# A change to a kernel

A Trainium2 kernel in Tile for eight cores. Each change is traced through the code before it is run; then its result is given, and at the end why.

## The inputs

From the reference program:

~~~python
kernel_name = 'mk_xattn_ffn_d1_seqx_r4_6b7252'
~~~

The reference program's inputs, by name, type and shape, before any split over the cores:

~~~text
x: bfloat16 [2, 512, 1024]
ctx_4096: bfloat16 [2, 1024, 1024]
L0_xattn_x1_scale: bfloat16 [1]
L0_xattn_x1_zp: bfloat16 [1]
L0_xattn_x2_scale: bfloat16 [1]
L0_xattn_x2_zp: bfloat16 [1]
L0_ffn_gate_w: bfloat16 [8, 1024]
L0_ffn_base_w: bfloat16 [1024, 1024]
L0_ffn_base_b: bfloat16 [1024]
L0_ffn_lora_A: bfloat16 [8, 16, 1024]
L0_ffn_lora_B: bfloat16 [8, 1024, 16]
~~~

## The kernel

This version passes the check below.

~~~python
from concourse import bass, mybir
from concourse.libnrt import PhysicalAddress, get_dma_mask_from_physical, logical_to_physical_core_id
from concourse.masks import make_identity
F32 = mybir.dt.float32
BF16 = mybir.dt.bfloat16
F16 = mybir.dt.float16
ALU = mybir.AluOpType
AF = mybir.ActivationFunctionType
ET = mybir.EngineType
P = 128
D = 1024
E = 8
R = 16
EPS = 1e-5
OFF = 1024.0
HALF = 512
def input_shard_spec():
    return {
        "x": ("core_a", ("core_b", "hbm"), None),
        "ctx_4096": ("core_a", None, None),
    }
def _phys(logical, arm):
    return logical_to_physical_core_id(logical % 128, arm.node_id_4, trn_type="TRN2")
def kernel(tc, ins, outs):
    nc = tc.nc
    out = outs[0][:, :, :].flatten_outer_dims()
    x = ins["x"][:, :, :].flatten_outer_dims()
    ctx = ins["ctx_4096"][:, :, :].flatten_outer_dims()
    W = ins["L0_ffn_base_w"][:, :]
    Bv = ins["L0_ffn_base_b"]
    A = ins["L0_ffn_lora_A"][:, :, :].flatten_outer_dims()
    LB, G = ins["L0_ffn_lora_B"][:, :, :], ins["L0_ffn_gate_w"][:, :]
    sc = [ins[f"L0_xattn_{n}"] for n in ("x1_scale", "x1_zp", "x2_scale", "x2_zp")]
    v, s, g, pe, sy = nc.vector, nc.scalar, nc.gpsimd, nc.tensor, nc.sync
    with (
        tc.sbuf_pool(name="const", bufs=1) as cp,
        tc.sbuf_pool(name="work", bufs=1) as wp,
        tc.psum_pool(name="pst", bufs=3) as pst,
        tc.psum_pool(name="psm", bufs=1) as psm,
    ):
        def col(nm, n=1, dt=F32):
            return cp.tile([P, n], dt, name=nm)
        ev = [wp.tile([P, 8, 512], BF16, name=f"ev{h}") for h in range(2)]
        res = [wp.tile([P, 8, 512], BF16, name=f"res{h}") for h in range(2)]
        mine = [wp.tile([P, 512], BF16, name=f"mine{h}") for h in range(2)]
        with (
            tc.manual_schedule(),
            tc.collective(
                replica_groups=[list(range(8))],
                shared_outs=[ev[0][:], ev[1][:], res[0][:], res[1][:]],
                sems=6,
            ) as cc,
        ):
            scal = col("scal", 4, BF16)
            xt = wp.tile([P, D], BF16, name="xt")
            cv = ctx.rearrange("(h p j) n -> p h j n", h=2, j=4)
            ct = [wp.tile([P, 2, D], BF16, name=f"ct{c}") for c in range(4)]
            wsh = wp.tile([P, D], BF16, name="wsh")
            at = wp.tile([P, D], BF16, name="at")
            gt = wp.tile([E, D], BF16, name="gt")
            bvt = wp.tile([1, D], BF16, name="bvt")
            lbt = wp.tile([64, E, 256], BF16, name="lbt")
            for h in range(2):
                sy.dma_start(xt[:, h * HALF : (h + 1) * HALF], x[:, h * HALF : (h + 1) * HALF])
            for i in (2, 3, 0, 1):
                s.dma_start(scal[:, i : i + 1], sc[i][:].rearrange("(a b) -> a b", b=1).broadcast_to([P, 1]))
            for j in range(2):
                sy.dma_start(ct[0][:, j], cv[:, 0, j, :])
            sy.dma_start(ct[1][:], cv[:, 0, 2:4, :])
            pid = nc.sync.partition_id()
            Wv = W.rearrange("(h r q) d -> h r q d", h=2, q=64)
            for h in range(2):
                sy.dma_start(
                    wsh[h * 64 : (h + 1) * 64, :],
                    Wv[h, bass.ds(pid, 1)].rearrange("r q d -> (r q) d"),
                )
            sy.dma_start(ct[2][:], cv[:, 1, 0:2, :])
            sy.dma_start(at[:], A)
            sy.dma_start(gt[:], G)
            sy.dma_start(ct[3][:], cv[:, 1, 2:4, :])
            sy.dma_start(lbt[:], LB.rearrange("e (p j) r -> p e (j r)", j=16))
            sy.dma_start(bvt[:], Bv[:].rearrange("(a b) -> a b", a=1))
            zt = cp.tile([P, HALF], BF16, name="zt")
            v.memset(zt[:], 0.0)
            nhalf = col("nhalf")
            v.memset(nhalf[:], -0.5)
            onesc = col("onesc", 1, F16)
            v.memset(onesc[:], 1.0)
            onesr = cp.tile([1, P], BF16, name="onesr")
            v.memset(onesr[:], 1.0)
            warm = col("warm")
            s.activation(warm[:], nhalf[:], AF.Sigmoid)
            idh = cp.tile([P, P], F16, name="idh")
            make_identity(nc, idh[:])
            idb = cp.tile([P, P], BF16, name="idb")
            v.tensor_copy(idb[:], idh[:])
            o = [psm.tile([P, HALF], F32, name=f"o{h}") for h in range(2)]
            def keep_warm(n):
                for _ in range(n):
                    pe.matmul(o[1][:], zt[:, 0:P], zt[:], start=True, stop=True)
            keep_warm(11)
            st1 = cp.tile([P, 2, 6], F32, name="st1")
            for h in range(2):
                v.bn_stats(st1[:, h, :], xt[:, h * HALF : (h + 1) * HALF])
            mv1 = col("mv1", 2)
            v.bn_aggr(mv1[:], st1[:])
            ve1 = col("ve1")
            g.tensor_scalar(ve1[:], mv1[:, 1:2], 1.0, EPS, op0=ALU.mult, op1=ALU.add)
            rstd1 = col("rstd1")
            g.tensor_tensor(rstd1[:], ve1[:], nhalf[:], op=ALU.pow)
            sf = col("sf", 4)
            v.tensor_copy(sf[:], scal[:])
            rs = col("rs", 4)
            v.reciprocal(rs[:], sf[:])
            zo = col("zo", 4)
            v.tensor_scalar(zo[:], sf[:], OFF, None, op0=ALU.add)
            rs1, z1o, rs2, z2o = rs[:, 0:1], zo[:, 1:2], rs[:, 2:3], zo[:, 3:4]
            q2 = [wp.tile([P, 2, D], F16, name=f"q2_{c}") for c in range(4)]
            def p1(eng, b):
                o_, i_ = q2[b // 2][:, b % 2], ct[b // 2][:, b % 2]
                if eng is s:
                    s.activation(o_, i_, AF.Identity, scale=rs2, bias=z2o)
                else:
                    eng.tensor_scalar(o_, i_, rs2, z2o, op0=ALU.mult, op1=ALU.add)
            y = [psm.tile([P, HALF], F32, name=f"y{h}") for h in range(2)]
            q1 = wp.tile([P, D], F16, name="q1")
            q1T = wp.tile([P, 2, 4, P], F16, name="q1T")
            def p2(b):
                o_ = q2[b // 2][:, b % 2]
                v.tensor_scalar(o_, o_, OFF, OFF + 255.0, op0=ALU.max, op1=ALU.min)
            def mm1(b):
                for h in range(2):
                    pe.matmul(
                        y[h][:],
                        q1T[:, b // 4, b % 4, :],
                        q2[b // 2][:, b % 2, h * HALF : (h + 1) * HALF],
                        start=False,
                        stop=b == 7,
                    )
            p1(s, 0)
            a1 = col("a1")
            v.tensor_mul(a1[:], rstd1[:], rs1)
            nb1 = col("nb1")
            v.tensor_scalar(nb1[:], mv1[:, 0:1], a1[:], z1o, op0=ALU.mult, op1=ALU.subtract)
            nz1 = col("nz1")
            g.tensor_scalar(nz1[:], z1o, -1.0, 0.0, op0=ALU.mult, op1=ALU.add)
            p1(g, 1)
            cs = col("cs")
            g.tensor_mul(cs[:], sf[:, 0:1], sf[:, 2:3])
            rcs = col("rcs")
            g.tensor_mul(rcs[:], rs1, rs2)
            hib = col("hib", 1, BF16)
            g.tensor_copy(hib[:], rcs[:])
            hif = col("hif")
            g.tensor_copy(hif[:], hib[:])
            lof = col("lof")
            g.tensor_sub(lof[:], rcs[:], hif[:])
            Lhi = cp.tile([P, P], BF16, name="Lhi")
            g.tensor_scalar(Lhi[:], idb[:], hif[:], 0.0, op0=ALU.mult, op1=ALU.add)
            Llo = cp.tile([P, P], BF16, name="Llo")
            g.tensor_scalar(Llo[:], idb[:], lof[:], 0.0, op0=ALU.mult, op1=ALU.add)
            ncz = col("ncz")
            g.tensor_mul(ncz[:], cs[:], z2o)
            p1(g, 4)
            Rhi = cp.tile([1, P], BF16, name="Rhi")
            g.tensor_scalar(Rhi[:], onesr[:], hif[0:1], 0.0, op0=ALU.mult, op1=ALU.add)
            Rlo = cp.tile([1, P], BF16, name="Rlo")
            g.tensor_scalar(Rlo[:], onesr[:], lof[0:1], 0.0, op0=ALU.mult, op1=ALU.add)
            ecs = col("ecs")
            g.tensor_mul(ecs[:], rcs[:], rcs[:])
            g.tensor_scalar(ecs[:], ecs[:], EPS, 0.0, op0=ALU.mult, op1=ALU.add)
            tpq = []
            for h in range(2):
                sl = slice(h * HALF, (h + 1) * HALF)
                v.tensor_scalar(q1[:, sl], xt[:, sl], a1[:], nb1[:], op0=ALU.mult, op1=ALU.subtract)
                v.tensor_scalar(q1[:, sl], q1[:, sl], OFF, OFF + 255.0, op0=ALU.max, op1=ALU.min)
                tp = pst.tile([P, 4, P], F16, name="tp")
                for j in range(4):
                    pe.transpose(tp[:, j, :], q1[:, bass.ds(h * HALF + j, P, step=4)], idh[:])
                tpq.append(tp)
            p2(0)
            v.tensor_scalar(q1T[:, 0], tpq[0][:], z1o, None, op0=ALU.subtract)
            s.activation(q1T[:, 1], tpq[1][:], AF.Identity, bias=nz1[:])
            for h in range(2):
                sl = slice(h * HALF, (h + 1) * HALF)
                pe.matmul(y[h][:], Lhi[:], xt[:, sl], start=True, stop=False)
                pe.matmul(y[h][:], Llo[:], xt[:, sl], start=False, stop=False)
            p2(1)
            mm1(0)
            mm1(1)
            tpw = pst.tile([P, 8, P], BF16, name="tp")
            for k in range(8):
                pe.transpose(tpw[:, k, :], wsh[:, k * P : (k + 1) * P], idb[:])
            sh = wp.tile([P, 2, 8, 64], BF16, name="sh")
            p1(v, 2)
            p2(2)
            p1(s, 3)
            for h in range(2):
                s.copy(sh[:, h], tpw[:, :, h * 64 : (h + 1) * 64])
            rsum = psm.tile([P, 1], F32, name="sm")
            for k in range(8):
                pe.matmul(rsum[:], q1T[:, k // 4, k % 4, :], onesc[:], start=k == 0, stop=k == 7)
            mm1(2)
            p2(3)
            mm1(3)
            for h in range(2):
                inc = cc.remote_dma_broadcast_einops(
                    ev[h][:],
                    sh[:, h].rearrange("p k q -> p (k q)"),
                    remote_sem=cc.sems[h],
                    repeat="R p f -> S p R f",
                )
                cc.wait_inc(cc.sems[h], inc, acquire=[ev[h][:]])
            tpa = pst.tile([P, 8, P], BF16, name="tp")
            for k in range(8):
                pe.transpose(tpa[:, k, :], at[:, k * P : (k + 1) * P], idb[:])
            tpg = pst.tile([P, 8, E], BF16, name="tp")
            for k in range(8):
                pe.transpose(tpg[:, k, :], gt[:, k * P : (k + 1) * P], idb[0:E, 0:E])
            AT = wp.tile([P, 8, P + E], BF16, name="AT")
            s.copy(AT[:, :, 0:P], tpa[:])
            s.copy(AT[:, :, P:], tpg[:])
            p1(g, 6)
            p1(v, 5)
            p2(4)
            mm1(4)
            p2(5)
            mm1(5)
            p1(v, 7)
            p2(7)
            p2(6)
            mm1(6)
            mm1(7)
            lb2 = wp.tile([64, 16, E, R], BF16, name="lb2")
            g.tensor_copy(
                lb2[:].rearrange("p j e r -> p e j r"),
                lbt[:].rearrange("p e (j r) -> p e j r", r=R),
            )
            junk = wp.tile([P, HALF], BF16, name="junk")
            ss = col("ss", 2)
            v.tensor_scalar(junk[:], y[0][:], 1.0, None, op0=ALU.mult, op1=ALU.add, accum_out=ss[:, 0:1])
            junk2 = wp.tile([P, HALF], BF16, name="junk2")
            s.activation(junk2[:], y[1][:], AF.Identity, accum_out=ss[:, 1:2])
            nmean = col("nmean")
            v.tensor_scalar(nmean[:], ss[:, 0:1], ss[:, 1:2], -1.0 / D, op0=ALU.add, op1=ALU.mult)
            xn = wp.tile([P, D], BF16, name="xn")
            v.tensor_scalar(xn[:, 0:HALF], y[0][:], nmean[:], None, op0=ALU.add)
            s.activation(xn[:, HALF:], y[1][:], AF.Identity, bias=nmean[:])
            xnT = wp.tile([P, 8, P], BF16, name="xnT")
            keep_warm(5)
            for h in range(2):
                tp = pst.tile([P, 4, P], BF16, name="tp")
                for k in range(4):
                    pe.transpose(tp[:, k, :], xn[:, (h * 4 + k) * P : (h * 4 + k + 1) * P], idb[:])
                v.tensor_copy(xnT[:, h * 4 : h * 4 + 4], tp[:])
                keep_warm(2 - h)
            vv = col("vv", 2)
            for h in range(2):
                s.activation(junk2[:], y[h][:], AF.Square, bias=nmean[:], accum_out=vv[:, h : h + 1])
            vs = col("vs")
            g.tensor_add(vs[:], vv[:, 0:1], vv[:, 1:2])
            g.tensor_scalar(vs[:], vs[:], 1.0 / D, ecs[:], op0=ALU.mult, op1=ALU.add)
            rstd = col("rstd")
            g.tensor_tensor(rstd[:], vs[:], nhalf[:], op=ALU.pow)
            rstd2 = col("rstd2")
            g.tensor_scalar(rstd2[:], rstd[:], 2.0, 0.0, op0=ALU.mult, op1=ALU.add)
            corr = col("corr")
            v.tensor_mul(corr[:], rsum[:], ncz[:])
            ncorr = col("ncorr")
            g.tensor_scalar(ncorr[:], corr[:], -1.0, 0.0, op0=ALU.mult, op1=ALU.add)
            lg = psm.tile([P, P + E], F32, name="sm")
            for k in range(8):
                pe.matmul(lg[:], xnT[:, k, :], AT[:, k, :], start=k == 0, stop=k == 7)
            def mm2(h):
                evv = ev[h][:].rearrange("p r (k q) -> p k r q", q=64)
                for k in range(8):
                    pe.matmul(o[h][:], xnT[:, k, :], evv[:, k], start=k == 0, stop=False)
            top = col("top", 8)
            v.max(top[:], lg[:, P:])
            tsum = col("tsum")
            v.tensor_scalar(tsum[:], top[:, 0:1], top[:, 1:2], -1.0, op0=ALU.add, op1=ALU.mult)
            nb = col("nb")
            v.tensor_mul(nb[:], tsum[:], rstd[:])
            sg = col("sg", E)
            s.activation(sg[:], lg[:, P:], AF.Sigmoid, scale=rstd2[:], bias=nb[:])
            BT = wp.tile([P, D], BF16, name="BT")
            tpb = pst.tile([P, 16, 64], BF16, name="tp")
            for j in range(16):
                pe.transpose(tpb[:, j, :], lb2[:, j].rearrange("p e r -> p (e r)"), idb[0:64, 0:64])
            s.copy(BT[:].rearrange("q (p j) -> q j p", j=16), tpb[:])
            for h in range(2):
                sl = slice(h * HALF, (h + 1) * HALF)
                pe.matmul(y[h][:], Rhi[:], bvt[:, sl], start=False, stop=False, skip_group_check=True)
                pe.matmul(y[h][:], Rlo[:], bvt[:, sl], start=False, stop=True, skip_group_check=True)
            x2b = wp.tile([P, D], F32, name="x2b")
            for h in range(2):
                sl = slice(h * HALF, (h + 1) * HALF)
                s.activation(x2b[:, sl], y[h][:], AF.Identity, scale=cs[:], bias=ncorr[:])
            mm2(0)
            wm = col("wm", E)
            v.scalar_tensor_tensor(wm[:], lg[:, P:], top[:, 1:2], sg[:], op0=ALU.is_ge, op1=ALU.mult)
            wl = cp.tile([P, E, R], BF16, name="wl")
            v.scalar_tensor_tensor(
                wl[:],
                lg[:, 0:P].rearrange("p (e r) -> p e r", r=R),
                2.0,
                wm[:].unsqueeze(2).broadcast_to([P, E, R]),
                op0=ALU.mult,
                op1=ALU.mult,
            )
            tpl = pst.tile([P, P], BF16, name="tp")
            pe.transpose(tpl[:], wl[:].rearrange("p e r -> p (e r)"), idb[:])
            wlT = cp.tile([P, P], BF16, name="wlT")
            v.tensor_copy(wlT[:], tpl[:])
            pe.matmul(o[0][:], wlT[:], BT[:, 0:HALF], start=False, stop=True)
            v.scalar_tensor_tensor(mine[0][:], o[0][:], rstd[:], x2b[:, 0:HALF], op0=ALU.mult, op1=ALU.add)
            mm2(1)
            pe.matmul(o[1][:], wlT[:], BT[:, HALF:], start=False, stop=True)
            v.scalar_tensor_tensor(mine[1][:], o[1][:], rstd[:], x2b[:, HALF:], op0=ALU.mult, op1=ALU.add)
            outv = out.rearrange("(r p) f -> p r f", p=P)
            for arm in tc.SwitchCoreId([ET.Pool, ET.SP]):
                me = arm.logical % 8
                base = arm.logical - me
                if me:
                    dst = _phys(base, arm)
                    mask = get_dma_mask_from_physical(arm.pa.phys, dst)
                    pa = PhysicalAddress.from_phys(dst)
                    for h in range(2):
                        cc.remote_dma(
                            res[h][:, me, :],
                            mine[h][:],
                            remote_sem=cc.sems[2 + 2 * h + (me >= 4)],
                            pid=pa.pnc,
                            routing_id=pa.rid,
                            dma_engine_mask=mask,
                        )
                else:
                    incs = [0, 0]
                    for r in range(1, 8):
                        m = get_dma_mask_from_physical(_phys(base + r, arm), arm.pa.phys)
                        incs[r >= 4] += m.bit_count()
                    for h in range(2):
                        sy.dma_start(outv[:, 0, h * HALF : (h + 1) * HALF], mine[h][:])
                        cc.wait_inc(cc.sems[2 + 2 * h], incs[0], acquire=[res[h][:, 1:4]])
                        sy.dma_start(outv[:, 1:4, h * HALF : (h + 1) * HALF], res[h][:, 1:4])
                    for h in range(2):
                        cc.wait_inc(cc.sems[3 + 2 * h], incs[1], acquire=[res[h][:, 4:8]])
                        sy.dma_start(outv[:, 4:8, h * HALF : (h + 1) * HALF], res[h][:, 4:8])
~~~

## The check

Each version is built for the chip and then run in the instruction-level simulator with its race detector on. The run must end, and the outputs must be finite and agree with the reference within bounds. A version can fail by a data race, a semaphore race, a deadlock, NaN or inf, wrong values, a read of memory that it has not written, or a refusal by the build. The simulator fills memory that was never written with NaN and refuses most reads of bytes that still belong to an earlier tile. Tile gives a tile its slot at its first write; tiles of one tag take their slots in the order in which the code first writes them, while other ready work may be reordered; a deadlock over slots is found when the kernel is built.

## Change 1, to the kernel above

~~~diff
--- before.py
+++ after.py
@@ -14,6 +14,7 @@
 EPS = 1e-5
 OFF = 1024.0
 HALF = 512
+WA = 64 + R + 1
 def input_shard_spec():
     return {
         "x": ("core_a", ("core_b", "hbm"), None),
@@ -28,7 +29,7 @@
     ctx = ins["ctx_4096"][:, :, :].flatten_outer_dims()
     W = ins["L0_ffn_base_w"][:, :]
     Bv = ins["L0_ffn_base_b"]
-    A = ins["L0_ffn_lora_A"][:, :, :].flatten_outer_dims()
+    A = ins["L0_ffn_lora_A"][:, :, :]
     LB, G = ins["L0_ffn_lora_B"][:, :, :], ins["L0_ffn_gate_w"][:, :]
     sc = [ins[f"L0_xattn_{n}"] for n in ("x1_scale", "x1_zp", "x2_scale", "x2_zp")]
     v, s, g, pe, sy = nc.vector, nc.scalar, nc.gpsimd, nc.tensor, nc.sync
@@ -40,7 +41,7 @@
     ):
         def col(nm, n=1, dt=F32):
             return cp.tile([P, n], dt, name=nm)
-        ev = [wp.tile([P, 8, 512], BF16, name=f"ev{h}") for h in range(2)]
+        ev = [wp.tile([P, 8, 8, n], BF16, name=f"ev{h}") for h, n in enumerate((WA, 64))]
         res = [wp.tile([P, 8, 512], BF16, name=f"res{h}") for h in range(2)]
         mine = [wp.tile([P, 512], BF16, name=f"mine{h}") for h in range(2)]
         with (
@@ -55,29 +56,28 @@
             xt = wp.tile([P, D], BF16, name="xt")
             cv = ctx.rearrange("(h p j) n -> p h j n", h=2, j=4)
             ct = [wp.tile([P, 2, D], BF16, name=f"ct{c}") for c in range(4)]
-            wsh = wp.tile([P, D], BF16, name="wsh")
-            at = wp.tile([P, D], BF16, name="at")
-            gt = wp.tile([E, D], BF16, name="gt")
+            ws = [wp.tile([n, D], BF16, name=f"ws{h}") for h, n in enumerate((WA, 64))]
             bvt = wp.tile([1, D], BF16, name="bvt")
             lbt = wp.tile([64, E, 256], BF16, name="lbt")
+            def load_scal(eng, i):
+                eng.dma_start(scal[:, i : i + 1], sc[i][:].rearrange("(a b) -> a b", b=1).broadcast_to([P, 1]))
             for h in range(2):
                 sy.dma_start(xt[:, h * HALF : (h + 1) * HALF], x[:, h * HALF : (h + 1) * HALF])
-            for i in (2, 3, 0, 1):
-                s.dma_start(scal[:, i : i + 1], sc[i][:].rearrange("(a b) -> a b", b=1).broadcast_to([P, 1]))
+            for i in (2, 3):
+                load_scal(s, i)
+            for i in (0, 1):
+                load_scal(g, i)
             for j in range(2):
                 sy.dma_start(ct[0][:, j], cv[:, 0, j, :])
             sy.dma_start(ct[1][:], cv[:, 0, 2:4, :])
             pid = nc.sync.partition_id()
             Wv = W.rearrange("(h r q) d -> h r q d", h=2, q=64)
             for h in range(2):
-                sy.dma_start(
-                    wsh[h * 64 : (h + 1) * 64, :],
-                    Wv[h, bass.ds(pid, 1)].rearrange("r q d -> (r q) d"),
-                )
-            sy.dma_start(ct[2][:], cv[:, 1, 0:2, :])
-            sy.dma_start(at[:], A)
-            sy.dma_start(gt[:], G)
-            sy.dma_start(ct[3][:], cv[:, 1, 2:4, :])
+                sy.dma_start(ws[h][0:64, :], Wv[h, bass.ds(pid, 1)].rearrange("r q d -> (r q) d"))
+            sy.dma_start(ws[0][64 : 64 + R, :], A[bass.ds(pid, 1)].rearrange("e r d -> (e r) d"))
+            sy.dma_start(ws[0][64 + R :, :], G[bass.ds(pid, 1), :])
+            for c in (2, 3):
+                sy.dma_start(ct[c][:], cv[:, 1, (c - 2) * 2 : (c - 2) * 2 + 2, :])
             sy.dma_start(lbt[:], LB.rearrange("e (p j) r -> p e (j r)", j=16))
             sy.dma_start(bvt[:], Bv[:].rearrange("(a b) -> a b", a=1))
             zt = cp.tile([P, HALF], BF16, name="zt")
@@ -93,7 +93,6 @@
             idh = cp.tile([P, P], F16, name="idh")
             make_identity(nc, idh[:])
             idb = cp.tile([P, P], BF16, name="idb")
-            v.tensor_copy(idb[:], idh[:])
             o = [psm.tile([P, HALF], F32, name=f"o{h}") for h in range(2)]
             def keep_warm(n):
                 for _ in range(n):
@@ -104,10 +103,9 @@
                 v.bn_stats(st1[:, h, :], xt[:, h * HALF : (h + 1) * HALF])
             mv1 = col("mv1", 2)
             v.bn_aggr(mv1[:], st1[:])
-            ve1 = col("ve1")
-            g.tensor_scalar(ve1[:], mv1[:, 1:2], 1.0, EPS, op0=ALU.mult, op1=ALU.add)
             rstd1 = col("rstd1")
-            g.tensor_tensor(rstd1[:], ve1[:], nhalf[:], op=ALU.pow)
+            g.tensor_scalar(rstd1[:], mv1[:, 1:2], EPS, -0.5, op0=ALU.add, op1=ALU.pow)
+            v.tensor_copy(idb[:], idh[:])
             sf = col("sf", 4)
             v.tensor_copy(sf[:], scal[:])
             rs = col("rs", 4)
@@ -116,8 +114,8 @@
             v.tensor_scalar(zo[:], sf[:], OFF, None, op0=ALU.add)
             rs1, z1o, rs2, z2o = rs[:, 0:1], zo[:, 1:2], rs[:, 2:3], zo[:, 3:4]
             q2 = [wp.tile([P, 2, D], F16, name=f"q2_{c}") for c in range(4)]
-            def p1(eng, b):
-                o_, i_ = q2[b // 2][:, b % 2], ct[b // 2][:, b % 2]
+            def p1(eng, b, lo=0, hi=D):
+                o_, i_ = q2[b // 2][:, b % 2, lo:hi], ct[b // 2][:, b % 2, lo:hi]
                 if eng is s:
                     s.activation(o_, i_, AF.Identity, scale=rs2, bias=z2o)
                 else:
@@ -125,11 +123,11 @@
             y = [psm.tile([P, HALF], F32, name=f"y{h}") for h in range(2)]
             q1 = wp.tile([P, D], F16, name="q1")
             q1T = wp.tile([P, 2, 4, P], F16, name="q1T")
-            def p2(b):
-                o_ = q2[b // 2][:, b % 2]
+            def p2(b, lo=0, hi=D):
+                o_ = q2[b // 2][:, b % 2, lo:hi]
                 v.tensor_scalar(o_, o_, OFF, OFF + 255.0, op0=ALU.max, op1=ALU.min)
-            def mm1(b):
-                for h in range(2):
+            def mm1(b, hs=(0, 1)):
+                for h in hs:
                     pe.matmul(
                         y[h][:],
                         q1T[:, b // 4, b % 4, :],
@@ -142,11 +140,9 @@
             v.tensor_mul(a1[:], rstd1[:], rs1)
             nb1 = col("nb1")
             v.tensor_scalar(nb1[:], mv1[:, 0:1], a1[:], z1o, op0=ALU.mult, op1=ALU.subtract)
+            p1(g, 1)
             nz1 = col("nz1")
             g.tensor_scalar(nz1[:], z1o, -1.0, 0.0, op0=ALU.mult, op1=ALU.add)
-            p1(g, 1)
-            cs = col("cs")
-            g.tensor_mul(cs[:], sf[:, 0:1], sf[:, 2:3])
             rcs = col("rcs")
             g.tensor_mul(rcs[:], rs1, rs2)
             hib = col("hib", 1, BF16)
@@ -159,16 +155,11 @@
             g.tensor_scalar(Lhi[:], idb[:], hif[:], 0.0, op0=ALU.mult, op1=ALU.add)
             Llo = cp.tile([P, P], BF16, name="Llo")
             g.tensor_scalar(Llo[:], idb[:], lof[:], 0.0, op0=ALU.mult, op1=ALU.add)
+            p1(g, 4)
+            cs = col("cs")
+            g.tensor_mul(cs[:], sf[:, 0:1], sf[:, 2:3])
             ncz = col("ncz")
-            g.tensor_mul(ncz[:], cs[:], z2o)
-            p1(g, 4)
-            Rhi = cp.tile([1, P], BF16, name="Rhi")
-            g.tensor_scalar(Rhi[:], onesr[:], hif[0:1], 0.0, op0=ALU.mult, op1=ALU.add)
-            Rlo = cp.tile([1, P], BF16, name="Rlo")
-            g.tensor_scalar(Rlo[:], onesr[:], lof[0:1], 0.0, op0=ALU.mult, op1=ALU.add)
-            ecs = col("ecs")
-            g.tensor_mul(ecs[:], rcs[:], rcs[:])
-            g.tensor_scalar(ecs[:], ecs[:], EPS, 0.0, op0=ALU.mult, op1=ALU.add)
+            g.tensor_scalar(ncz[:], z2o, cs[:], -1.0, op0=ALU.mult, op1=ALU.mult)
             tpq = []
             for h in range(2):
                 sl = slice(h * HALF, (h + 1) * HALF)
@@ -181,6 +172,22 @@
             p2(0)
             v.tensor_scalar(q1T[:, 0], tpq[0][:], z1o, None, op0=ALU.subtract)
             s.activation(q1T[:, 1], tpq[1][:], AF.Identity, bias=nz1[:])
+            sh = [wp.tile([P, 8, n], BF16, name=f"sh{h}") for h, n in enumerate((WA, 64))]
+            for h, n in enumerate((WA, 64)):
+                tpw = pst.tile([P, 8, n], BF16, name="tp")
+                for k in range(8):
+                    pe.transpose(tpw[:, k, :], ws[h][:, k * P : (k + 1) * P], idb[0:n, 0:n])
+                s.copy(sh[h][:], tpw[:])
+                if h == 0:
+                    p1(s, 3)
+            for h in range(2):
+                inc = cc.remote_dma_broadcast_einops(
+                    ev[h][:].rearrange("p r k q -> p r (k q)"),
+                    sh[h][:].rearrange("p k q -> p (k q)"),
+                    remote_sem=cc.sems[h],
+                    repeat="R p f -> S p R f",
+                )
+                cc.wait_inc(cc.sems[h], inc, acquire=[ev[h][:]])
             for h in range(2):
                 sl = slice(h * HALF, (h + 1) * HALF)
                 pe.matmul(y[h][:], Lhi[:], xt[:, sl], start=True, stop=False)
@@ -188,42 +195,21 @@
             p2(1)
             mm1(0)
             mm1(1)
-            tpw = pst.tile([P, 8, P], BF16, name="tp")
-            for k in range(8):
-                pe.transpose(tpw[:, k, :], wsh[:, k * P : (k + 1) * P], idb[:])
-            sh = wp.tile([P, 2, 8, 64], BF16, name="sh")
-            p1(v, 2)
-            p2(2)
-            p1(s, 3)
-            for h in range(2):
-                s.copy(sh[:, h], tpw[:, :, h * 64 : (h + 1) * 64])
             rsum = psm.tile([P, 1], F32, name="sm")
             for k in range(8):
                 pe.matmul(rsum[:], q1T[:, k // 4, k % 4, :], onesc[:], start=k == 0, stop=k == 7)
+            p1(v, 2)
+            p2(2)
             mm1(2)
             p2(3)
             mm1(3)
-            for h in range(2):
-                inc = cc.remote_dma_broadcast_einops(
-                    ev[h][:],
-                    sh[:, h].rearrange("p k q -> p (k q)"),
-                    remote_sem=cc.sems[h],
-                    repeat="R p f -> S p R f",
-                )
-                cc.wait_inc(cc.sems[h], inc, acquire=[ev[h][:]])
-            tpa = pst.tile([P, 8, P], BF16, name="tp")
-            for k in range(8):
-                pe.transpose(tpa[:, k, :], at[:, k * P : (k + 1) * P], idb[:])
-            tpg = pst.tile([P, 8, E], BF16, name="tp")
-            for k in range(8):
-                pe.transpose(tpg[:, k, :], gt[:, k * P : (k + 1) * P], idb[0:E, 0:E])
-            AT = wp.tile([P, 8, P + E], BF16, name="AT")
-            s.copy(AT[:, :, 0:P], tpa[:])
-            s.copy(AT[:, :, P:], tpg[:])
-            p1(g, 6)
-            p1(v, 5)
+            corr = col("corr")
+            v.tensor_mul(corr[:], rsum[:], ncz[:])
+            p1(s, 5)
             p2(4)
             mm1(4)
+            p1(s, 6, 0, HALF)
+            p1(g, 6, HALF, D)
             p2(5)
             mm1(5)
             p1(v, 7)
@@ -231,78 +217,75 @@
             p2(6)
             mm1(6)
             mm1(7)
+            ecs = col("ecs")
+            g.tensor_mul(ecs[:], rcs[:], rcs[:])
+            g.tensor_scalar(ecs[:], ecs[:], EPS * D, 0.0, op0=ALU.mult, op1=ALU.add)
             lb2 = wp.tile([64, 16, E, R], BF16, name="lb2")
             g.tensor_copy(
                 lb2[:].rearrange("p j e r -> p e j r"),
                 lbt[:].rearrange("p e (j r) -> p e j r", r=R),
             )
-            junk = wp.tile([P, HALF], BF16, name="junk")
+            Rhi = cp.tile([1, P], BF16, name="Rhi")
+            g.tensor_scalar(Rhi[:], onesr[:], hif[0:1], 0.0, op0=ALU.mult, op1=ALU.add)
+            Rlo = cp.tile([1, P], BF16, name="Rlo")
+            g.tensor_scalar(Rlo[:], onesr[:], lof[0:1], 0.0, op0=ALU.mult, op1=ALU.add)
+            junk = wp.tile([P, D], BF16, name="junk")
             ss = col("ss", 2)
-            v.tensor_scalar(junk[:], y[0][:], 1.0, None, op0=ALU.mult, op1=ALU.add, accum_out=ss[:, 0:1])
-            junk2 = wp.tile([P, HALF], BF16, name="junk2")
-            s.activation(junk2[:], y[1][:], AF.Identity, accum_out=ss[:, 1:2])
+            v.tensor_scalar(junk[:, 0:HALF], y[0][:], 1.0, None, op0=ALU.mult, op1=ALU.add, accum_out=ss[:, 0:1])
+            s.activation(junk[:, HALF:], y[1][:], AF.Identity, accum_out=ss[:, 1:2])
             nmean = col("nmean")
             v.tensor_scalar(nmean[:], ss[:, 0:1], ss[:, 1:2], -1.0 / D, op0=ALU.add, op1=ALU.mult)
             xn = wp.tile([P, D], BF16, name="xn")
             v.tensor_scalar(xn[:, 0:HALF], y[0][:], nmean[:], None, op0=ALU.add)
             s.activation(xn[:, HALF:], y[1][:], AF.Identity, bias=nmean[:])
             xnT = wp.tile([P, 8, P], BF16, name="xnT")
-            keep_warm(5)
+            keep_warm(3)
+            BT = wp.tile([P, D], BF16, name="BT")
+            tpb = pst.tile([P, 16, 64], BF16, name="tp")
+            for j in range(16):
+                pe.transpose(tpb[:, j, :], lb2[:, j].rearrange("p e r -> p (e r)"), idb[0:64, 0:64])
             for h in range(2):
                 tp = pst.tile([P, 4, P], BF16, name="tp")
                 for k in range(4):
                     pe.transpose(tp[:, k, :], xn[:, (h * 4 + k) * P : (h * 4 + k + 1) * P], idb[:])
                 v.tensor_copy(xnT[:, h * 4 : h * 4 + 4], tp[:])
-                keep_warm(2 - h)
-            vv = col("vv", 2)
-            for h in range(2):
-                s.activation(junk2[:], y[h][:], AF.Square, bias=nmean[:], accum_out=vv[:, h : h + 1])
-            vs = col("vs")
-            g.tensor_add(vs[:], vv[:, 0:1], vv[:, 1:2])
-            g.tensor_scalar(vs[:], vs[:], 1.0 / D, ecs[:], op0=ALU.mult, op1=ALU.add)
+            vv = col("vv")
+            s.activation(junk[:], xn[:], AF.Square, accum_out=vv[:])
+            rr = col("rr")
+            g.tensor_scalar(rr[:], vv[:], ecs[:], -0.5, op0=ALU.add, op1=ALU.pow)
+            rstd2 = col("rstd2")
+            g.tensor_scalar(rstd2[:], rr[:], 64.0, 0.0, op0=ALU.mult, op1=ALU.add)
             rstd = col("rstd")
-            g.tensor_tensor(rstd[:], vs[:], nhalf[:], op=ALU.pow)
-            rstd2 = col("rstd2")
-            g.tensor_scalar(rstd2[:], rstd[:], 2.0, 0.0, op0=ALU.mult, op1=ALU.add)
-            corr = col("corr")
-            v.tensor_mul(corr[:], rsum[:], ncz[:])
-            ncorr = col("ncorr")
-            g.tensor_scalar(ncorr[:], corr[:], -1.0, 0.0, op0=ALU.mult, op1=ALU.add)
-            lg = psm.tile([P, P + E], F32, name="sm")
-            for k in range(8):
-                pe.matmul(lg[:], xnT[:, k, :], AT[:, k, :], start=k == 0, stop=k == 7)
-            def mm2(h):
-                evv = ev[h][:].rearrange("p r (k q) -> p k r q", q=64)
-                for k in range(8):
-                    pe.matmul(o[h][:], xnT[:, k, :], evv[:, k], start=k == 0, stop=False)
-            top = col("top", 8)
-            v.max(top[:], lg[:, P:])
-            tsum = col("tsum")
-            v.tensor_scalar(tsum[:], top[:, 0:1], top[:, 1:2], -1.0, op0=ALU.add, op1=ALU.mult)
-            nb = col("nb")
-            v.tensor_mul(nb[:], tsum[:], rstd[:])
-            sg = col("sg", E)
-            s.activation(sg[:], lg[:, P:], AF.Sigmoid, scale=rstd2[:], bias=nb[:])
-            BT = wp.tile([P, D], BF16, name="BT")
-            tpb = pst.tile([P, 16, 64], BF16, name="tp")
-            for j in range(16):
-                pe.transpose(tpb[:, j, :], lb2[:, j].rearrange("p e r -> p (e r)"), idb[0:64, 0:64])
-            s.copy(BT[:].rearrange("q (p j) -> q j p", j=16), tpb[:])
+            g.tensor_scalar(rstd[:], rr[:], 32.0, 0.0, op0=ALU.mult, op1=ALU.add)
             for h in range(2):
                 sl = slice(h * HALF, (h + 1) * HALF)
                 pe.matmul(y[h][:], Rhi[:], bvt[:, sl], start=False, stop=False, skip_group_check=True)
                 pe.matmul(y[h][:], Rlo[:], bvt[:, sl], start=False, stop=True, skip_group_check=True)
+            v.tensor_copy(BT[:].rearrange("q (p j) -> q j p", j=16), tpb[:])
             x2b = wp.tile([P, D], F32, name="x2b")
-            for h in range(2):
-                sl = slice(h * HALF, (h + 1) * HALF)
-                s.activation(x2b[:, sl], y[h][:], AF.Identity, scale=cs[:], bias=ncorr[:])
-            mm2(0)
+            s.activation(x2b[:, 0:HALF], y[0][:], AF.Identity, scale=cs[:], bias=corr[:])
+            lg = psm.tile([P, E, R + 1], F32, name="sm")
+            for k in range(8):
+                pe.matmul(lg[:], xnT[:, k, :], ev[0][:, :, k, 64:], start=k == 0, stop=k == 7)
+            def mm2(h, ks):
+                for k in ks:
+                    pe.matmul(o[h][:], xnT[:, k, :], ev[h][:, :, k, 0:64], start=k == 0, stop=False)
+            mm2(0, range(8))
+            top = col("top", 8)
+            v.max(top[:], lg[:, :, R])
+            tsum = col("tsum")
+            v.tensor_scalar(tsum[:], top[:, 0:1], top[:, 1:2], -32.0, op0=ALU.add, op1=ALU.mult)
+            nb = col("nb")
+            v.tensor_mul(nb[:], tsum[:], rr[:])
+            sg = col("sg", E)
+            s.activation(sg[:], lg[:, :, R], AF.Sigmoid, scale=rstd2[:], bias=nb[:])
+            s.activation(x2b[:, HALF:], y[1][:], AF.Identity, scale=cs[:], bias=corr[:])
             wm = col("wm", E)
-            v.scalar_tensor_tensor(wm[:], lg[:, P:], top[:, 1:2], sg[:], op0=ALU.is_ge, op1=ALU.mult)
+            v.scalar_tensor_tensor(wm[:], lg[:, :, R], top[:, 1:2], sg[:], op0=ALU.is_ge, op1=ALU.mult)
             wl = cp.tile([P, E, R], BF16, name="wl")
             v.scalar_tensor_tensor(
                 wl[:],
-                lg[:, 0:P].rearrange("p (e r) -> p e r", r=R),
+                lg[:, :, 0:R],
                 2.0,
                 wm[:].unsqueeze(2).broadcast_to([P, E, R]),
                 op0=ALU.mult,
@@ -314,7 +297,7 @@
             v.tensor_copy(wlT[:], tpl[:])
             pe.matmul(o[0][:], wlT[:], BT[:, 0:HALF], start=False, stop=True)
             v.scalar_tensor_tensor(mine[0][:], o[0][:], rstd[:], x2b[:, 0:HALF], op0=ALU.mult, op1=ALU.add)
-            mm2(1)
+            mm2(1, range(8))
             pe.matmul(o[1][:], wlT[:], BT[:, HALF:], start=False, stop=True)
             v.scalar_tensor_tensor(mine[1][:], o[1][:], rstd[:], x2b[:, HALF:], op0=ALU.mult, op1=ALU.add)
             outv = out.rearrange("(r p) f -> p r f", p=P)
~~~

### Trace

1. Hunks in diff order.
 - `WA = 64 + R + 1` = 81. `A` stays 3-D.
 - `ev` becomes `[P, 8, 8, n]` with n = 81, 64.
 - `wsh`, `at`, `gt` become `ws[0]` (81 rows) and `ws[1]` (64 rows), loaded per core with `pid`; two of the four scalars are loaded from `g`.
 - `idb` copy moves later; `rstd1` becomes one Pool instruction.
 - `p1`, `p2`, `mm1` gain range arguments.
 - `cs`, `ncz`, `ecs`, `Rhi`, `Rlo` move, and `ncz` takes a minus sign.
 - Transposes of `ws` (tag `tp`), `sh` and both broadcasts move ahead of the `y` matmuls.
 - `AT` goes; `corr` moves; block 6 is split between `s` and `g`.
 - Variance comes from `xn`; `rr` replaces `rstd` with factors 32 and 64.
 - `tpb` moves ahead of the `xn` transposes.
 - `lg` becomes `[P, E, R + 1]`, read from `ev[0]`; `mm2` reads `ev[h][:, :, k, 0:64]`.

2. Is every row of `ws` written? `ws[0][0:64]` comes from W, `ws[0][64:80]` from `A[bass.ds(pid, 1)]` (16 rows), and `ws[0][80:81]` from `G[bass.ds(pid, 1), :]`: 81 rows. `ws[1]` has 64. With E = 8 and eight cores, pid 0, 3 and 7 select experts 0, 3 and 7, all in bounds.

3. Is `scal` complete? `s` loads columns 2, 3 and `g` loads 0, 1, all before `v.tensor_copy(sf[:], scal[:])`. The tile's dependencies cover both queues.

4. Is `idb` read before its write? The copy follows `bn_aggr`. The first readers, `Lhi` and the `ws` transposes, come later in the text.

5. Slots of `tp`, three one-bank slots. tpq0 takes 0, tpq1 takes 1, tpw for h=0 takes 2; then, likely, tpw for h=1 takes 0, tpb takes 1, the two xn tiles take 2 and 0, and tpl takes the first xn tile's slot again. The second tpw needs a free slot, for instance tpq0's once `q1T[:, 0]` is finished on `v`; that needs `p2(0)`, hence `p1(s, 0)`, none of it behind PE's later work. tpl's slot needs the first xn copy on `v`, whose input is PE work issued before tpl. No cycle. The fixed tiles o0, o1, y0, y1, sm take five banks: eight in all. tpw at n=81 is 8*81*2 = 1296 B, inside a bank.

6. Where do the transposes of `ws[0]` land? The line is `pe.transpose(tpw[:, k, :], ws[h][:, k * P : (k + 1) * P], idb[0:n, 0:n])`, with n = 81 and BF16 output. At k=0 the output is elements 0 to 80 of the bank, an odd count. At k=1 it starts at element 81, byte 162, which is 2 modulo 4. At k=2 it starts at byte 324, aligned; at k=7 at byte 1134, again 2 modulo 4. The Trainium skill's PSUM page states that a PE transpose of 2-byte elements writes two slots as one 4-byte word: the first takes the half its address names, the second the other half of that same word, and a last slot without a partner is paired with zero.

7. That rule by hand. k=0: elements 0/1 up to 78/79 land properly, and element 80 fills the low half of a word whose high half (element 81) becomes 0. k=1: its column 0 goes to element 81, and its column 1 goes to the other half of that word, element 80, replacing the gate value of k=0. Column 2 goes to 83 and column 3 to 82, and so on. Column 80 goes to element 161 with zero at element 160, which should have held column 79 of k=1. So every odd k has its columns shifted and swapped, and every even k loses its gate column to the following k. The last even k=6 is overwritten likewise by k=7.

8. Does a later line repair it? `s.copy(sh[h][:], tpw[:])` copies the layout as named by the access pattern, and the broadcast sends `sh[0]` to `ev[0]`. `lg` and `mm2(0)` then read those columns. Nothing reorders them. In the earlier code the runs were 128 wide and `E` = 8 wide, even and aligned at each k, so this case did not arise. The h=1 tile has n=64: 128-byte steps, clean. The result is finite but wrong wherever the rule is modelled.

9. Could the build refuse it instead? Byte 162 is a multiple of the element size 2, which the element-alignment rule allows. The 4-byte write rule is given for VectorE and ScalarE, with transposes listed as writing the input dtype. The skill states no refusal for such a transpose, so wrong data is the better-supported outcome.

10. Broadcast shapes: `ev[0]` as `p r (k q)` is 8 blocks of 648 contiguous elements and `sh[0]` flattens to 648. Sems 0 and 1 keep their own `wait_inc` with acquire of the whole tile before `lg` and `mm2`. `sh[1]` needs `p1(s, 3)`, which needs `ct[1]`, `rs2` and `z2o`, all local to the core; no cross-core cycle appears.

11. Blocks of `q2`: p1 covers 0 (s), 1 and 4 (g), 3 (s), 2 (v), 5 (s), 6 in two halves, 7 (v). Each `p2` follows its p1 in the text and each `mm1` its `p2`. `corr` reads `rsum` before `lg` takes the single `sm` slot, after all eight rsum matmuls.

12. Arithmetic: `rr = (sum + EPS*D*rcs^2)^-0.5`, so 32*rr is rstd because sqrt(1024) = 32, and 64*rr is twice that; `tsum` with -32 agrees. `ncz` negated makes `corr` equal to the former `ncorr`. Squaring bf16 `xn` adds only rounding noise. `lg[:, :, R]` is eight gate logits in expert order, and `v.max` gets eight values. The PSUM reads of `BT` and `lg` are on `v` and `s`, never on Pool. The bias matmuls follow the last mean read of `y`, and each x2b half follows them.

13. Weighing: synchronization, slots, indices and scale factors close. The odd 81-wide transpose is certain on every schedule, and by the stated word-pair rule it scrambles half of the weight and adapter chunks and destroys gate columns. The forecast is finite wrong values; the remaining uncertainty is whether the simulator follows that pairing, or the builder rejects it.

Verdict before the run: it gives wrong values (chance of passing: 33 in 100).

### Result

The version was refused by the build.

~~~text
AssertionError: tensor_scalar on nc.gpsimd: op0=add and op1=pow must each be one of bypass, add, subtract, mult, max, min, is_equal, is_gt, is_ge, is_le, is_lt, the Pool engine's TENSOR_SCALAR op set (neuron-cc: NCC_IXCG966 "Instruction engine check failed (Pool)"; a bit-vector op pair is a Vector-engine-only form there, NCC_IBIR766). not_equal and the bit-vector ops run on nc.vector.tensor_scalar; divide, pow, mod and abs_max on neither engine's tensor_scalar
~~~

## Trying a fix

The message refuses a tensor_scalar on nc.gpsimd with op0=add and op1=pow, because pow is outside the Pool engine's TENSOR_SCALAR op set. The change folded two instructions into one for rstd1: g.tensor_scalar(rstd1[:], mv1[:, 1:2], EPS, -0.5, op0=ALU.add, op1=ALU.pow). That is the first such line in the text. The line for rr has the same pair of ops with ecs[:] and -0.5, so it would be refused next. The message also denies pow to nc.vector.tensor_scalar, so moving the lines to v cures nothing. A repair can form the sum first and raise it to -0.5 by another instruction. The kernel before the change did this with g.tensor_tensor and nhalf, which built and passed. Both places take that form; the Pool placement and the factors 32 and 64 stay.

~~~diff
--- before.py
+++ after.py
@@ -105,5 +105,7 @@
             v.bn_aggr(mv1[:], st1[:])
             rstd1 = col("rstd1")
-            g.tensor_scalar(rstd1[:], mv1[:, 1:2], EPS, -0.5, op0=ALU.add, op1=ALU.pow)
+            ve1 = col("ve1")
+            g.tensor_scalar(ve1[:], mv1[:, 1:2], 1.0, EPS, op0=ALU.mult, op1=ALU.add)
+            g.tensor_tensor(rstd1[:], ve1[:], nhalf[:], op=ALU.pow)
             v.tensor_copy(idb[:], idh[:])
             sf = col("sf", 4)
@@ -253,5 +255,7 @@
             s.activation(junk[:], xn[:], AF.Square, accum_out=vv[:])
             rr = col("rr")
-            g.tensor_scalar(rr[:], vv[:], ecs[:], -0.5, op0=ALU.add, op1=ALU.pow)
+            vs = col("vs")
+            g.tensor_add(vs[:], vv[:], ecs[:])
+            g.tensor_tensor(rr[:], vs[:], nhalf[:], op=ALU.pow)
             rstd2 = col("rstd2")
             g.tensor_scalar(rstd2[:], rr[:], 64.0, 0.0, op0=ALU.mult, op1=ALU.add)
~~~

Both pow operations return to the Pool form that passed before, nhalf is written early, and two one-column tiles add only a few bytes per partition. No other printed Pool tensor_scalar uses an op outside the set. The main risk is a fault the refusal hid: the 81-wide BF16 transposes of ws[0] start at byte 162 for k=1 and have an odd count, which may be refused or give wrong values, as steps 6 and 7 argue. Chance of passing: 42 in 100.

The patched version stopped with an error in the simulator.

~~~text
concourse.bass_interp.WorkerFailure: Worker process crashed during simulation: 1 (exit code 1), 2 (exit code 1), 3 (exit code 1), 4 (exit code 1), 5 (exit code 1), 6 (exit code 1), 7 (exit code 1), 8 (exit code 1)
Worker 1 raised ValueError: Offset 81 is not aligned to 4
(The other workers' errors are in this exception's `raised`, and on stderr.)
~~~

### A second try, on top of the first

The first try's cause held: its refusal is gone, and the second fault now shows. The printed error of worker 1 names offset 81 and alignment to 4, but no instruction. The likely one is the transpose of ws[0] into tpw[:, k, :]. With n = 81, k=1 starts at element 81, byte 162, which is 2 modulo 4. The mm2 read at element 81 is unlikely, as lg reads element 145 earlier. Steps 6 and 7 named this transpose, though as wrong values. By the Trainium skill's PSUM page, such 2-byte elements go out in pairs as whole words. A repair has to start every k on a word and leave the last odd element a spare partner. Padding the PSUM step to 84 does both; copying only 81 columns leaves sh, ev and the broadcast as the change made them.

~~~diff
--- before.py
+++ after.py
@@ -177,8 +177,8 @@
             sh = [wp.tile([P, 8, n], BF16, name=f"sh{h}") for h, n in enumerate((WA, 64))]
             for h, n in enumerate((WA, 64)):
-                tpw = pst.tile([P, 8, n], BF16, name="tp")
+                tpw = pst.tile([P, 8, n + -n % 4], BF16, name="tp")
                 for k in range(8):
-                    pe.transpose(tpw[:, k, :], ws[h][:, k * P : (k + 1) * P], idb[0:n, 0:n])
-                s.copy(sh[h][:], tpw[:])
+                    pe.transpose(tpw[:, k, 0:n], ws[h][:, k * P : (k + 1) * P], idb[0:n, 0:n])
+                s.copy(sh[h][:], tpw[:, :, 0:n])
                 if h == 0:
                     p1(s, 3)
~~~

Starts become multiples of 84 elements, or 168 bytes, so each is word-aligned whichever unit the message counts in. The zero beside element 80 falls in padding that nothing reads. The tile takes 1344 of 2048 bytes, and the h=1 tile keeps 64. The k=0 transpose, also of odd count, seems to have passed. Remaining risks are a check on odd counts, a like rule for the odd SBUF offsets in sh and ev, and unseen numerical or race faults. Chance of passing: 77 in 100.

The patched version passed the check.

The run confirms the split powers and the padded step of `tpw` together, in the simulator only: the patched version was not run on a chip. The patch cures both faults and adds no ordering. It gives up the two merged Pool instructions and leaves three pad columns for each `k` in the `ws[0]` tile. By the word rule a step of 82 would also do. No printed place is left to mend.

## Why change 1 failed

The op set that decides the refusal comes from the message itself. Before the change, each Pool `tensor_scalar` kept to `mult` and `add`, and each power went through `tensor_tensor` with `nhalf`, set to -0.5.

The second fault has its rule in the Trainium skill's PSUM page: a PE transpose of 2-byte elements sends two slots as one 4-byte word, so every run has to start on a word boundary, and a last slot without a partner is paired with zero. Runs of 128 and of 8 elements kept this before the change; runs of 81 do not. The simulator's message names no instruction, but a pass after only the PSUM tile's step changed bears out the transposes into `tpw`. On a chip the page gives wrong data for that layout, not an error.

The trace in hindsight. No step tested the two merged Pool lines for legality. Step 1 noted "`rstd1` becomes one Pool instruction", and step 12 checked only the arithmetic of `rr`. The form of the two powers in the earlier kernel was a hint, not proof.

The forecast of finite wrong values in step 13 was false: the build refused the version, so it produced no values. With that refusal mended, the layout of step 6 did not give values either: the simulator stopped with an error. Step 9 had weighed a refusal of the transposes by the build, but took wrong data as better supported.

Step 6 found the place. The wrong data of steps 7 and 8 rest on the PSUM page's word-pair rule and were not seen in a run. One sentence of step 7, "every odd k has its columns shifted and swapped", goes too far: in an odd k only the odd-numbered columns move, two elements down, while each even-numbered column, the first of its pair, lands at its own address. The patched version has runs that start at multiples of 168 bytes, and the zero beside each lone last element falls in a pad column that `tpw[:, :, 0:n]` leaves out.

To carry over. When a change folds two instructions into one two-op `tensor_scalar`, check each op against the set of the engine that issues it; an op that passes in Pool's `tensor_tensor`, as `pow` does here, is not thereby allowed in its `tensor_scalar`. When it packs 2-byte PE transposes side by side in PSUM, give each run a start on a 4-byte boundary and an odd run a spare element.
